# A change to a kernel

A Trainium2 kernel in raw Bass. Each change is traced through the code before it is run; then its result is given, and at the end why.

## The inputs

From the reference program:

~~~python
kernel_name = 'mk_adj_ffn_d1_adj_r2_d27da9'
~~~

The reference program's inputs, by name, type and shape:

~~~text
x: float32 [64, 128, 256]
adj: int32 [128, 128]
L0_gnn_W: float32 [256, 128]
L0_gnn_a: float32 [2, 128, 1]
L0_ffn_gate_w: float32 [16, 256]
L0_ffn_expert_bias: float32 [16]
L0_ffn_shared_gate_up: float32 [512, 256]
L0_ffn_shared_down: float32 [256, 256]
L0_ffn_expert_gate_up: float32 [16, 512, 256]
L0_ffn_expert_down: float32 [16, 256, 256]
~~~

## The kernel

This version passes the check below. Parts that the changes do not touch are left out, as marked.

~~~python
from contextlib import ExitStack
import concourse.bass as bass
from concourse import mybir
ALU = mybir.AluOpType
ACT = mybir.ActivationFunctionType
AX_X = mybir.AxisListType.X
F32 = mybir.dt.float32
F32R = mybir.dt.float32r
BF16 = mybir.dt.bfloat16
I32 = mybir.dt.int32
U32 = mybir.dt.uint32
P = 128
TILES = 64
TOKENS = TILES * P
D = 256
KD = D // P
O = 128
FF = 256
KF = FF // P
E = 16
TOP = 3
EPS = 1e-5
SLOPE = 0.2
NEG = -1e9
GS = 4
GROUPS = TILES // GS
REGION = TOKENS + P
TAG, GATE = D, D + E
ROW = D + 2 * E
LIST_ROWS = E * REGION + P
NO_ROW = 4 * TOKENS * TOP
SLOTS = (TOKENS * TOP + E * (P - 1)) // P
SLOTS += -SLOTS % 4
WIDE = 2 * FF
WX = KD * WIDE + KF * D
RING = 4
C_ID, C_LOW = 0, P
C_IOTA = 2 * P
C_BASE = C_IOTA + E
C_TAG = C_BASE + E
# ... lines 41 to 48 stand in the diff
    c = np.zeros((P, C_ALL), np.float32)
    p = np.arange(P)
    c[:, C_ID:C_ID + P] = np.eye(P)
    c[:, C_LOW:C_LOW + P] = p[:, None] < p[None, :]
    c[:, C_IOTA:C_IOTA + E] = np.arange(E)
    c[:, C_BASE:C_BASE + E] = np.arange(E) * REGION
    c[:, C_TAG:C_TAG + GS] = TOP * (P * np.arange(GS)[None, :] + p[:, None]) - 1
# ... lines 56 to 61 stand in the diff
        def sb(name, shape, dt):
            return ctx.enter_context(nc.sbuf_tensor(name, shape, dt))
        def sem(name):
            return ctx.enter_context(nc.semaphore(name))
        def wait(eng, s, value):
            if not (isinstance(value, int) and value <= 0):
                eng.wait_ge(s, value)
        def wait_alone(eng, s, value):
            value = value if isinstance(value, int) else eng.to_reg(value)
            eng.wait_ge(s_const, 16 * CONSTS)
            eng.wait_ge(s, value)
        lists = nc.dram_tensor("lists", [LIST_ROWS, ROW], F32).ap()
        split_w = nc.dram_tensor("split_w", [E, P, 2, WX], F32).ap()
        routed = nc.dram_tensor("routed", [TOKENS * TOP, D], F32).ap()
        routed_t = routed.rearrange("(t p k) d -> t p (k d)", p=P, k=TOP)
        X1 = sb("X1", [P, TILES, D], F32)
        ln2 = sb("ln2", [P, TILES, 2], F32)
        cs = sb("cs", [P, C_ALL], F32)
# ... lines 80 to 86 stand in the diff
        ats = sb("ats", [P, 2], F32)
        gws = sb("gws", [P, KD, E], F32)
        bias_s = sb("bias_s", [P, E], F32)
        adj_i = sb("adj_i", [P, P], I32)
# ... lines 91 to 93 left out
        wst = sb("wst", [P, WX], F32)
# ... lines 95 to 99 left out
        mv2 = sb("mv2", [P, GS, 2], F32)
        nw2 = sb("nw2", [P, 5, GS], F32)
# ... lines 102 to 104 left out
        att = sb("att", [P, GS, P], F32)
# ... lines 106 to 110 left out
        x2 = [sb(f"x2_{i}", [P, GS, ROW], F32) for i in range(2)]
# ... lines 112 to 126 left out
        before = sb("before", [P, 2, E], BF16)
# ... lines 128 to 131 left out
        pos = [sb(f"pos_{i}", [P, GS * TOP], I32) for i in range(2)]
        cnt = sb("cnt", [P, E], F32)
        nti = sb("nti", [P, E], I32)
        ntf = sb("ntf", [P, E], F32)
        cum = sb("cum", [P, E], F32)
# ... lines 137 to 143 stand in the diff
        xTh = sb("xTh", [P, 2, KD, P], F32R)
        xTl = sb("xTl", [P, 2, KD, P], F32R)
        gate = sb("gate", [P, 2, FF], F32)
        hid = sb("hid", [P, 2, FF], F32)
        hTh = sb("hTh", [P, 2, KF, P], F32R)
        hTl = sb("hTl", [P, 2, KF, P], F32R)
        ysb = [sb(f"ysb_{i}", [P, D], F32) for i in range(4)]
        yr = ring[:, 0].rearrange("p h c -> p (h c)").bitcast(F32).rearrange("p (u c) -> p u c", u=4)
        bank = [ctx.enter_context(nc.psum_tensor(f"bank{i}", [P, 512], F32)) for i in range(8)]
        p_t = bank[0:2]
        p_h = bank[2:4]
        p_n, p_pt, p_o = bank[4], bank[5], bank[6]
        p_lg = bank[7][:, 0:GS * E]
        p_rk = bank[7][:, 256:256 + GS * E]
        p_xT, p_gu, p_hT, p_y = bank[0:2], bank[2:4], bank[4:6], bank[6:8]
        s_const = sem("const_loaded")
        s_x = [sem(f"x_loaded{i}") for i in range(2)]
        s_wa = sem("wa_product")
        s_prep = sem("vector_prepared")
        s_win = sem("weights_in")
        s_whi = sem("weights_high")
# ... lines 165 to 168 left out
        s_ex2 = sem("guess2_steps")
        s_xn1 = sem("xn1_ready")
        s_t1 = sem("xn1_transposed")
        s_xnT = sem("xnT_ready")
# ... lines 173 to 184 stand in the diff
        s_ez = sem("exp_logits")
        s_rt = sem("route_steps")
        s_rk = sem("ranks")
        s_pos = sem("position_steps")
        s_scat = [sem(f"scattered{i}") for i in range(2)]
        s_cnt = sem("counts")
        s_tb = sem("table_steps")
        s_rows = sem("table_rows")
        s_pad = [sem(f"padded{i}") for i in range(2)]
        s_xl = [sem(f"list_tile_loaded{i}") for i in range(4)]
        s_w = sem("expert_weights_loaded")
        s_xsh = sem("shared_tile_ready")
        s_tx = sem("tile_transposed")
        s_xh = sem("tile_high")
        s_xlo = sem("tile_low")
        s_gu = sem("gate_up")
        s_sg = sem("gate_ready")
        s_hid = sem("hidden_ready")
        s_th = sem("hidden_transposed")
        s_hh = sem("hidden_high")
        s_hl = sem("hidden_low")
        s_dn = sem("down")
        s_y = sem("result_ready")
        s_dest = sem("dest_ready")
        s_ys = [sem(f"result_scattered{i}") for i in range(4)]
        s_yl = [sem(f"routed_loaded{i}") for i in range(4)]
        s_acc = sem("routed_added")
        s_fin = sem("tile_finished")
        s_store = sem("stored")
# ... lines 214 to 225 stand in the diff
                return None
            return n + lag, (p + lag) % 2, r + (p + lag) // 2
        def stages(eng, *parts):
            def step(n, p, r):
                for lag, part in parts:
                    g = ahead(n, p, r, lag)
                    if g is not None:
                        part(*g)
# ... lines 234 to 242 stand in the diff
                body(j, j % 4, j // 4, j < SLOTS)
            with eng.Fori(SLOTS // 4 + 1, total // 4 - 1) as i:
                for u in range(4):
                    body(4 * i + u, u, i, False)
            for j in range(total - 4, total + 1):
                body(j, j % 4, j // 4, False)
        def kind(j, in_b, lag):
            if not isinstance(j, int):
                return "list" if in_b else "shared"
            return "list" if 0 <= j + lag < SLOTS else "shared" if SLOTS <= j + lag < SLOTS + TILES else None
        block = ctx.enter_context(nc.Block())
        @block.sync
        def _(sp):
            for dst, src in ((cs[:], consts), (wts[:], wt), (ats[:], at), (gws[:], gate_wt), (bias_s[:], bias),
                             (adj_i[:], adj), (wext[:, :, 0:O], w)):
                sp.dma_start(dst, src).then_inc(s_const, 16)
            def load_x(c, p, r):
                wait(sp, s_x[p], 16 * r)
                sp.dma_start(X1[:, bass.ds(4 * c, 4), :], xg[bass.ds(c, 1)].squeeze(0)).then_inc(s_x[p], 16)
            def load_weights(m):
                wait(sp, s_wlo, m)
                sp.dma_start(wst[:], weights[bass.ds(m, 1)].squeeze(0)).then_inc(s_win, 16)
            def store_weights(e, p, r):
                sp.wait_ge(s_whi, e + 2)
                sp.wait_ge(s_wlo, e + 2)
                sp.dma_start(split_w[bass.ds(e, 1)].squeeze(0), ring[:, p].bitcast(F32)).then_inc(s_wout[p], 16)
# ... lines 269 to 277 left out
            stages(sp, (0, expert_weights))
            sp.wait_ge(s_rows, 1)
            pad = cs[:, C_PAD:C_PAD + ROW]
            sp.dma_start(lists[E * REGION:E * REGION + P, :], pad).then_inc(s_pad[0], 16)
            for e in range(0, E, 2):
                c = sp.value_load(counts_i[0:1, e:e + 1], min_val=0, max_val=TOKENS)
                sp.dma_start(lists[bass.ds(c + e * REGION, P), :], pad).then_inc(s_pad[0], 16)
            sp.wait_ge(s_wout[0], 16 * (E // 2))
            sp.wait_ge(s_wout[1], 16 * (E // 2))
            for e in range(RING - 1):
                wait(sp, s_w, 16 * e)
                sp.dma_start(ring[:, e].bitcast(F32), split_w[e]).then_inc(s_w, 16)
            sp.wait_ge(s_scat[0], 16 * GROUP_SCATTERS * (GROUPS // 2))
            sp.wait_ge(s_scat[1], 16 * GROUP_SCATTERS * (GROUPS // 2))
# ... lines 292 to 298 stand in the diff
                with sp.If(first == 1):
                    e = sp.value_load(table[0:1, 0, bass.ds(j, 1)], min_val=0, max_val=E - RING)
                    sp.wait_ge(s_dn, j)
                    sp.wait_ge(s_w, 16 * (e + RING - 1))
                    sp.dma_start(ring[:, bass.ds((e + RING - 1) % RING, 1)].squeeze(1).bitcast(F32),
                                 split_w[bass.ds(e + RING - 1, 1)].squeeze(0)).then_inc(s_w, 16)
                with sp.Else():
                    pass
            for j in range(3):
# ... lines 308 to 322 stand in the diff
                            sp.wait_ge(s_ys[i], 16 * (SLOTS // 4))
                    wait(sp, s_fin, 2 * (j - SLOTS - 3) - 1)
                    sp.dma_start(yr[:, u], routed_t[bass.ds(j - SLOTS, 1)].squeeze(0)).then_inc(s_yl[u], 16)
                if kind(j, in_b, -4) == "shared":
                    sp.wait_ge(s_fin, 2 * (j - SLOTS - 3))
                    sp.dma_start(out[bass.ds(j - SLOTS - 4, 1)].squeeze(0),
                                 X1[:, bass.ds(j - SLOTS - 4, 1)].squeeze(1)).then_inc(s_store, 16)
            each_tile(sp, step_b)
            for t in range(TILES - 3, TILES):
                sp.wait_ge(s_fin, 2 * t + 2)
                sp.dma_start(out[t], X1[:, t]).then_inc(s_store, 16)
            sp.wait_ge(s_store, 16 * TILES)
        @block.gpsimd
        def _(pool):
            def scatter(a, p, r):
                wait_alone(pool, s_pos, POS_STEPS * a + POS_STEPS)
                for j in range(GS):
                    for k in range(TOP):
                        i = TOP * j + k
                        nc.gpsimd.indirect_dma_start(
                            out=lists, out_offset=bass.IndirectOffsetOnAxis(ap=pos[p][:, i:i + 1], axis=0),
                            in_=x2[p][:, j, :], in_offset=None).then_inc(s_scat[p], 16)
            stages(pool, (0, scatter))
            def take_dest(j, u, r):
                wait_alone(pool, s_xl[u], 16 * r + 16)
                wait(pool, s_ys[u], 16 * r)
                e = pool.value_load(table[0:1, 0, bass.ds(j, 1)], min_val=0, max_val=E - 1)
                nc.gpsimd.tensor_copy(dest[u][:], xs[u][:, bass.ds(e + TAG, 1)])
                nc.gpsimd.tensor_copy(gate_j[u][:], xs[u][:, bass.ds(e + GATE, 1)]).then_inc(s_dest, 1)
            def scatter_y(j, u):
                wait_alone(pool, s_y, j + 1)
                pool.wait_ge(s_dest, j + 1)
# ... lines 355 to 358 left out
            def add_routed(t, u, r0):
                pool.wait_ge(s_yl[u], 16 * r0 + 16)
                for k in range(1, TOP):
                    if k > 1:
                        pool.wait_ge(s_acc, (TOP - 1) * t + k - 1)
                    nc.gpsimd.tensor_tensor(yr[:, u, 0:D], yr[:, u, 0:D], yr[:, u, k * D:(k + 1) * D],
                                            ALU.add).then_inc(s_acc, 1)
            pool.wait_ge(s_rows, 1)
# ... lines 367 to 377 left out
        def _(act):
            nc.scalar.preload_act_table_set("natural_log_exp_and_others")
            act.wait_ge(s_const, 16 * CONSTS)
            def split_high(m, p, r):
                act.wait_ge(s_win, 16 * m + 16)
                if isinstance(m, int) and m == 0:
                    nc.scalar.activation(shared[:, 0], wst[:], ACT.Copy).then_inc(s_whi, 1)
                    return
                wait(act, s_wout[p], 16 * r)
                nc.scalar.activation(ring[:, p, 0], wst[:], ACT.Copy).then_inc(s_whi, 1)
            def guess(steps, ln_steps, count, nw, g):
# ... lines 389 to 391 left out
                nc.scalar.activation(nw[:, 2], nw[:, 1], ACT.Exp, scale=-0.5).then_inc(steps, 1)
            def guess1(g, p, r):
                guess(s_ex1, s_ln1, LN1_STEPS * g + 3, nw1, g)
            def guess2(b, p, r):
                guess(s_ex2, s_x1, X1_STEPS * b + 5, nw2, b)
            def exp_logits(a, p, r):
# ... lines 398 to 403 stand in the diff
                for j in range(GS):
                    last = nc.scalar.activation(prob[:, j], att[:, j], ACT.Exp, bias=nmax[:, j:j + 1],
                                                accum_out=psums[:, j:j + 1])
                last.then_inc(s_exp, 1)
            def norm1(c, p, r):
                act.wait_ge(s_ln1, LN1_STEPS * c + LN1_STEPS)
                wait(act, s_t1, c - 1)
                for j in range(GS):
                    last = nc.scalar.activation(xn1[:, p, j], X1[:, bass.ds(4 * c + j, 1)].squeeze(1), ACT.Identity,
                                                bias=ln1[:, p, j, 1:2], scale=ln1[:, p, j, 0:1])
                last.then_inc(s_xn1, 1)
            def copy_probT(b, p, r):
                act.wait_ge(s_tp, b + 1)
                wait(act, s_out, b)
                nc.scalar.activation(probT[:].rearrange("p j e -> p (j e)"), p_pt[:], ACT.Copy).then_inc(s_pT, 1)
            def copy_xnT(c, p, r):
                act.wait_ge(s_t1, c + 1)
                wait(act, s_h, c)
                nc.scalar.activation(xnT[:, 0], p_t[0][:], ACT.Copy)
                nc.scalar.activation(xnT[:, 1], p_t[1][:], ACT.Copy).then_inc(s_xnT, 1)
            def copy_h(c, p, r):
                act.wait_ge(s_h, c + 1)
                wait(act, s_out, c - 1)
                wait(act, s_x1, X1_STEPS * (c - 2) + 2)
                for i in range(2):
# ... lines 429 to 434 stand in the diff
                nc.scalar.activation(x2T[:, 0], p_t[0][:], ACT.Copy)
                nc.scalar.activation(x2T[:, 1], p_t[1][:], ACT.Copy).then_inc(s_x2T, 1)
# ... lines 437 to 461 stand in the diff
                wait(act, s_ys[u], 16 * r)
                act.wait_ge(s_dest, j + 1)
                nc.scalar.activation(ysb[u][:], p_y[u % 2][:, 0:D], ACT.Copy, scale=gate_j[u][:, 0:1]).then_inc(s_y, 1)
            def norm_shared(j, u):
                t = j - SLOTS
                wait(act, s_tx, j - 3)
                if isinstance(j, int) and j < SLOTS + 4:
                    act.wait_ge(s_dest, j - 3)
                nc.scalar.activation(xs[u][:, 0:D], X1[:, bass.ds(t, 1)].squeeze(1), ACT.Identity,
                                     bias=ln2[:, bass.ds(t, 1), 1], scale=ln2[:, bass.ds(t, 1), 0]).then_inc(s_xsh, 1)
            tile_high(0, 0)
            tile_high(1, 1)
            def step_b(j, u, r, in_b):
                if kind(j, in_b, -1):
# ... lines 476 to 486 left out
        def _(dve):
            dve.wait_ge(s_const, 16 * CONSTS)
            nc.vector.tensor_copy(low_ones[:, 0:P], cs[:, C_LOW:C_LOW + P])
            nc.vector.memset(low_ones[:, P:2 * P], 1.0)
            nc.vector.memset(before[:, 0], 0.0)
            nc.vector.tensor_copy(tagbase[:], cs[:, C_TAG:C_TAG + GS])
            nc.vector.tensor_scalar(mask[:], adj_i[:], -1.0, 1.0, ALU.mult, ALU.add).then_inc(s_prep, 1)
            dve.wait_ge(s_prep, 1)
            nc.vector.tensor_scalar(mask[:], mask[:], NEG, None, ALU.mult).then_inc(s_prep, 1)
            dve.wait_ge(s_wa, 1)
            nc.vector.tensor_copy(wext[:, :, O:O + 2],
                                  p_h[0][:, 0:2 * KD].rearrange("p (k c) -> p k c", k=KD)).then_inc(s_prep, 1)
            def split_low(m, p):
                dve.wait_ge(s_whi, m + 1)
                first = isinstance(m, int) and m == 0
# ... lines 502 to 518 stand in the diff
                at0 = LN1_STEPS * c
                for j in range(GS):
                    last = nc.vector.bn_stats(st[:, j], X1[:, bass.ds(4 * c + j, 1)].squeeze(1))
                last.then_inc(s_ln1, 1)
                wait_alone(dve, s_ln1, at0 + 1)
# ... lines 524 to 526 left out
                dve.wait_ge(s_ln1, at0 + 2)
                nc.vector.tensor_scalar(nw1[:, 0], mv[:, :, 1], EPS, None, ALU.add).then_inc(s_ln1, 1)
            def newton(steps, at0, nw, mean, scale, shift):
                nc.vector.scalar_tensor_tensor(nw[:, 3], nw[:, 0], -0.5, nw[:, 2], ALU.mult, ALU.mult).then_inc(steps, 1)
                dve.wait_ge(steps, at0 + 1)
                nc.vector.tensor_tensor(nw[:, 4], nw[:, 3], nw[:, 2], ALU.mult).then_inc(steps, 1)
                dve.wait_ge(steps, at0 + 2)
                nc.vector.scalar_tensor_tensor(scale, nw[:, 4], 1.5, nw[:, 2], ALU.add, ALU.mult).then_inc(steps, 1)
                dve.wait_ge(steps, at0 + 3)
                nc.vector.scalar_tensor_tensor(shift, mean, -1.0, scale, ALU.mult, ALU.mult).then_inc(steps, 1)
            def newton1(c, p, r):
                dve.wait_ge(s_ex1, 2 * c + 2)
                wait(dve, s_xn1, c - 1)
                newton(s_ln1, LN1_STEPS * c + 3, nw1, mv[:, :, 0], ln1[:, p, :, 0], ln1[:, p, :, 1])
            def add_graph(b, p, r):
                dve.wait_ge(s_out, b + 1)
                at0 = X1_STEPS * b
                nc.vector.reciprocal(rsum[:], psums[:]).then_inc(s_x1, 1)
                dve.wait_ge(s_x1, at0 + 1)
                for j in range(GS):
                    xt = X1[:, bass.ds(4 * b + j, 1), 0:O].squeeze(1)
                    nc.vector.scalar_tensor_tensor(xt, p_o[:, j * O:(j + 1) * O], rsum[:, j:j + 1], xt,
                                                   ALU.mult, ALU.add)
                xh = X1[:, bass.ds(4 * b, GS), O:D]
                nc.vector.tensor_tensor(xh, xh, hsb[:, p, :, 0:O], ALU.add).then_inc(s_x1, 1)
                wait_alone(dve, s_x1, at0 + 2)
                for j in range(GS):
                    last = nc.vector.bn_stats(st2[:, j], X1[:, bass.ds(4 * b + j, 1)].squeeze(1))
                last.then_inc(s_x1, 1)
                wait_alone(dve, s_x1, at0 + 3)
                for j in range(GS):
                    last = nc.vector.bn_aggr(mv2[:, j], st2[:, j])
# ... lines 559 to 576 stand in the diff
                nc.vector.tensor_scalar(aff1[:], ez[:], 1.0, None, ALU.add).then_inc(s_rt, 1)
                dve.wait_ge(s_rt, at0 + 1)
                nc.vector.reciprocal(aff[:], aff1[:]).then_inc(s_rt, 1)
                dve.wait_ge(s_rt, at0 + 2)
                nc.vector.tensor_tensor(score[:], aff[:], bias_s[:].unsqueeze(1).to_broadcast([P, GS, E]),
                                        ALU.add).then_inc(s_rt, 1)
                wait_alone(dve, s_rt, at0 + 3)
# ... lines 584 to 586 left out
                wait_alone(dve, s_rt, at0 + 4)
# ... lines 588 to 590 left out
                dve.wait_ge(s_rt, at0 + 5)
                nc.vector.tensor_copy(topf[:], topi[:, :, 0:TOP]).then_inc(s_rt, 1)
                dve.wait_ge(s_rt, at0 + 6)
# ... lines 594 to 598 left out
                dve.wait_ge(s_rt, at0 + 7)
                with nc.allow_low_precision("zeros and ones"):
                    nc.vector.tensor_reduce(taken[:], onehot[:].rearrange("p j k e -> p j e k"), AX_X,
                                            ALU.add).then_inc(s_rt, 1)
                dve.wait_ge(s_rt, at0 + 8)
                nc.vector.tensor_tensor(sel[:], taken[:], aff[:], ALU.mult)
                nc.vector.scalar_tensor_tensor(tag1[:], onehot[:, :, 2], 2.0, taken[:], ALU.mult,
                                               ALU.add).then_inc(s_rt, 1)
                dve.wait_ge(s_rt, at0 + 9)
                nc.vector.tensor_tensor(tag2[:], tag1[:], onehot[:, :, 1], ALU.add)
                nc.vector.tensor_reduce(den[:, 0], sel[:], AX_X, ALU.add).then_inc(s_rt, 1)
                dve.wait_ge(s_rt, at0 + 10)
                nc.vector.tensor_tensor(x2[p][:, :, TAG:GATE], tag2[:],
                                        tagbase[:].unsqueeze(2).to_broadcast([P, GS, E]), ALU.add)
                nc.vector.tensor_scalar(den[:, 1], den[:, 0], 1e-9, None, ALU.add).then_inc(s_rt, 1)
                dve.wait_ge(s_rt, at0 + 11)
# ... lines 615 to 617 left out
                dve.wait_ge(s_rt, at0 + 12)
                with nc.allow_low_precision("whole numbers up to 64"):
                    nc.vector.tensor_tensor(before[:, 1 - p], before[:, p], newly[:], ALU.add)
                nc.vector.tensor_tensor(x2[p][:, :, GATE:ROW], aff[:], den[:, 2].unsqueeze(2).to_broadcast([P, GS, E]),
                                        ALU.mult).then_inc(s_rt, 1)
            def positions(a, p, r):
                at0 = POS_STEPS * a
                dve.wait_ge(s_rk, a + 1)
                nc.vector.tensor_tensor(rankb[:], p_rk.rearrange("p (j e) -> p j e", j=GS),
                                        cs[:, C_BASE:C_BASE + E].unsqueeze(1).to_broadcast([P, GS, E]),
                                        ALU.add).then_inc(s_pos, 1)
                dve.wait_ge(s_pos, at0 + 1)
                for j in range(GS):
                    last = nc.vector.tensor_tensor(selpos[:, j], onehot[:, j],
                                                   rankb[:, j].unsqueeze(1).to_broadcast([P, TOP, E]), ALU.mult)
                last.then_inc(s_pos, 1)
                dve.wait_ge(s_pos, at0 + 2)
                nc.vector.tensor_reduce(posf[:], selpos[:], AX_X, ALU.add).then_inc(s_pos, 1)
                dve.wait_ge(s_pos, at0 + 3)
                nc.vector.tensor_copy(pos[p][:], posf[:].rearrange("p j k -> p (j k)")).then_inc(s_pos, 1)
# ... lines 638 to 645 stand in the diff
            nc.vector.tensor_scalar(ntf[:], cnt[:], 1.0 / P, (P - 1) / 2 / P, ALU.mult, ALU.add).then_inc(s_tb, 1)
            nc.vector.tensor_copy(counts_i[:], cnt[0:1, :])
            dve.wait_ge(s_tb, 2)
# ... lines 649 to 652 left out
            nc.vector.tensor_tensor_scan(cum[:], cs[:, C_ONE:C_ONE + E], ntf[:], 0.0, ALU.mult, ALU.add)\
                .then_inc(s_tb, 1)
            dve.wait_ge(s_tb, 5)
            jt = cs[:, C_TILE:C_TILE + 2]
# ... lines 657 to 666 stand in the diff
            nc.vector.tensor_tensor(ej[:, 3], jt, ej[:, 1], ALU.is_equal)
            nc.vector.tensor_scalar(ej[:, 4], ej[:, 0], float(REGION), None, ALU.mult)
            nc.vector.tensor_scalar(ej[:, 6], ej[:, 0], float(E - RING), None, ALU.is_le)
            nc.vector.tensor_scalar(tv[:, 0], ej[:, 0], float(E - 1), None, ALU.min).then_inc(s_tb, 1)
            dve.wait_ge(s_tb, 9)
            nc.vector.scalar_tensor_tensor(ej[:, 5], ej[:, 2], float(P), ej[:, 4], ALU.mult, ALU.add)
            nc.vector.tensor_tensor(tv[:, 2], ej[:, 3], ej[:, 6], ALU.mult).then_inc(s_tb, 1)
            dve.wait_ge(s_tb, 10)
# ... lines 675 to 681 stand in the diff
                                        xTh[:, u % 2].rearrange("p k t -> p (k t)").bitcast(F32),
                                        ALU.subtract).then_inc(s_xlo, 1)
            def hidden_low(j, u):
                dve.wait_ge(s_hh, j + 1)
                nc.vector.tensor_tensor(hTl[:, u % 2].rearrange("p k t -> p (k t)"), p_hT[u % 2][:, 0:FF],
                                        hTh[:, u % 2].rearrange("p k t -> p (k t)").bitcast(F32),
# ... lines 688 to 694 stand in the diff
                t = j - SLOTS
                xt = X1[:, bass.ds(t, 1)].squeeze(1)
                dve.wait_ge(s_acc, (TOP - 1) * (t + 1))
                dve.wait_ge(s_xsh, t + 1)
                nc.vector.tensor_tensor(xt, yr[:, u, 0:D], xt, ALU.add).then_inc(s_fin, 1)
                dve.wait_ge(s_fin, 2 * t + 1)
                dve.wait_ge(s_dn, j + 1)
                nc.vector.tensor_tensor(xt, p_y[u % 2][:, 0:D], xt, ALU.add).then_inc(s_fin, 1)
            tile_low(0, 0)
            tile_low(1, 1)
            def step_b(j, u, r, in_b):
                if kind(j, in_b, -1):
# ... lines 707 to 709 left out
                if kind(j, in_b, 2):
                    tile_low(j + 2, (u + 2) % 4)
                if kind(j, in_b, -1) == "shared":
# ... lines 713 to 715 left out
        def _(pe):
            pe.wait_ge(s_const, 16 * CONSTS)
            for k in range(KD):
                last = nc.tensor.matmul(p_h[0][:, 2 * k:2 * k + 2], wts[:, k * P:(k + 1) * P], ats[:],
                                        start=True, stop=True)
            last.then_inc(s_wa, 1)
# ... lines 722 to 728 stand in the diff
                    last = nc.tensor.matmul(dst, ident, hsb[:, p, j, O:O + 1].to_broadcast([P, P]),
                                            start=False, stop=True)
                last.then_inc(s_nb, 1)
            def transpose_prob(b, p, r):
                pe.wait_ge(s_exp, b + 1)
                wait(pe, s_pT, b)
                for j in range(GS):
                    last = nc.tensor.transpose(p_pt[:, j * P:(j + 1) * P], prob[:, j], ident)
# ... lines 737 to 743 stand in the diff
                        last = nc.tensor.transpose(p_t[k][:, j * P:(j + 1) * P], xn1[:, p, j, k * P:(k + 1) * P], ident)
                last.then_inc(s_t1, 1)
            def attend(b, p, r):
                pe.wait_ge(s_pT, b + 1)
                wait(pe, s_x1, X1_STEPS * (b - 1) + 2)
                for j in range(GS):
                    last = nc.tensor.matmul(p_o[:, j * O:(j + 1) * O], probT[:, j], hsb[:, p, j, 0:O],
                                            start=True, stop=True)
                last.then_inc(s_out, 1)
            def ranks(a, p, r):
                pe.wait_ge(s_rt, ROUTE_STEPS * a + 8)
                nc.tensor.matmul(p_rk, lower, taken[:].rearrange("p j e -> p (j e)"), start=True, stop=False)
                for j in range(GS - 1):
                    n = GS - 1 - j
                    nc.tensor.matmul(p_rk[:, (j + 1) * E:].rearrange("p (j e) -> p j e", j=n), ones,
                                     taken[:, j:j + 1].to_broadcast([P, n, E]), start=False, stop=False)
                nc.tensor.matmul(p_rk.rearrange("p (j e) -> p j e", j=GS), ones,
                                 before[:, p:p + 1].to_broadcast([P, GS, E]), start=False, stop=True).then_inc(s_rk, 1)
            def project(c, p, r):
                pe.wait_ge(s_xnT, c + 1)
                wait(pe, s_hsb, c)
                for j in range(GS):
                    for k in range(KD):
                        last = nc.tensor.matmul(p_h[j // 2][:, (j % 2) * (O + 2):(j % 2 + 1) * (O + 2)],
                                                xnT[:, k, j * P:(j + 1) * P], wext[:, k],
# ... lines 769 to 776 stand in the diff
                last.then_inc(s_t2, 1)
            def logits(b, p, r):
                pe.wait_ge(s_x2T, b + 1)
                wait(pe, s_ez, b)
                for j in range(GS):
                    for k in range(KD):
# ... lines 783 to 798 stand in the diff
                if what == "list":
# ... lines 800 to 853 stand in the diff
    import numpy as np
    import concourse.bacc as bacc
    from concourse.bass_utils import run_bass_kernel_spmd
# ... lines 857 to 859 left out
    gate_up = np.concatenate([np.asarray(L0_ffn_shared_gate_up)[None], np.asarray(L0_ffn_expert_gate_up)])
    down = np.concatenate([np.asarray(L0_ffn_shared_down)[None], np.asarray(L0_ffn_expert_down)])
    weights = np.concatenate([chunks(gate_up.transpose(0, 2, 1)), chunks(down.transpose(0, 2, 1))], axis=2)
    w = np.asarray(L0_gnn_W)
    arrays = {
        "x": np.asarray(x),
        "adj": np.asarray(adj),
# ... lines 867 to 881 left out
~~~

## The check

Each version is built for the chip and then run in the instruction-level simulator with its race detector on. The run must end, and the outputs must be finite and agree with the reference within bounds. A version can fail by a data race, a semaphore race, a deadlock, NaN or inf, wrong values, a read of memory that it has not written, or a refusal by the build. The simulator fills memory that was never written with NaN and refuses most reads of bytes that still belong to an earlier tile.

## Change 1, to the kernel above

~~~diff
--- before.py
+++ after.py
@@ -41,8 +41,9 @@
 C_TILE = C_TAG + GS
 C_PAD = C_TILE + 2
 C_ONE = C_PAD + ROW
-C_ALL = C_ONE + E
-LN1_STEPS, ATT_STEPS, X1_STEPS, ROUTE_STEPS, POS_STEPS = 7, 4, 10, 13, 4
+C_MOVE = C_ONE + E
+C_ALL = C_MOVE + E
+LN1_STEPS, ATT_STEPS, X1_STEPS, ROUTE_STEPS, POS_STEPS = 7, 3, 9, 13, 4
 GROUP_SCATTERS = GS * TOP
 def constants():
     import numpy as np
@@ -56,6 +57,8 @@
     c[:, C_TILE:C_TILE + 2] = P * np.arange(2)[None, :] + p[:, None]
     c[:, C_PAD + TAG:C_PAD + GATE] = NO_ROW
     c[:, C_ONE:C_ONE + E] = 1.0
+    place = 2 * WX * (np.arange(E + 1) % RING)
+    c[:, C_MOVE:C_MOVE + E] = place[1:] - place[:-1]
     return c
 def build(nc, x, adj, w, wt, at, gate_wt, bias, weights, consts, out):
     with ExitStack() as ctx:
@@ -80,7 +83,7 @@
         ident = cs[:, C_ID:C_ID + P]
         ring = sb("ring", [P, RING, 2, WX], F32R)
         shared = sb("shared", [P, 2, WX], F32R)
-        table = sb("table", [1, 3, 2 * P], I32)
+        table = sb("table", [1, 4, 2 * P], I32)
         counts_i = sb("counts_i", [1, E], I32)
         wext = sb("wext", [P, KD, O + 2], F32)
         wts = sb("wts", [P, D], F32)
@@ -137,7 +140,8 @@
         ended = sb("ended", [P, 2, E], F32)
         tmp2 = sb("tmp2", [P, 2, E], F32)
         ej = sb("ej", [P, 8, 2], F32)
-        tv = sb("tv", [P, 3, 2], F32)
+        tv = sb("tv", [P, 4, 2], F32)
+        tmp3 = sb("tmp3", [P, 2, E], F32)
         xs = [sb(f"xs_{i}", [P, ROW], F32) for i in range(4)]
         gate_j = [sb(f"gate_j_{i}", [P, 1], F32) for i in range(4)]
         dest = [sb(f"dest_{i}", [P, 1], I32) for i in range(4)]
@@ -173,12 +177,14 @@
         s_h = sem("h_product")
         s_hsb = sem("h_ready")
         s_nb = sem("neighbour_rows")
+        s_slope = sem("scores_sloped")
         s_att = sem("attention_steps")
         s_exp = sem("prob_ready")
         s_tp = sem("prob_transposed")
         s_pT = sem("probT_ready")
         s_out = sem("attended")
         s_x1 = sem("x1_steps")
+        s_x2 = sem("x2_ready")
         s_t2 = sem("x2_transposed")
         s_x2T = sem("x2T_ready")
         s_lg = sem("logits")
@@ -214,12 +220,12 @@
         CONSTS = 7
         xg = x.rearrange("(g j) p d -> g p j d", j=GS)
         def each_group(eng, body):
-            for n in range(-3, 3):
+            for n in range(-4, 2):
                 body(n, n % 2, n // 2)
             with eng.Fori(1, (GROUPS - 4) // 2) as i:
+                body(2 * i, 0, i)
                 body(2 * i + 1, 1, i)
-                body(2 * i + 2, 0, i + 1)
-            for n in range(GROUPS - 3, GROUPS):
+            for n in range(GROUPS - 4, GROUPS):
                 body(n, n % 2, n // 2)
         def ahead(n, p, r, lag):
             if isinstance(n, int) and not 0 <= n + lag < GROUPS:
@@ -234,9 +240,9 @@
             each_group(eng, step)
         def each_tile(eng, body):
             total = SLOTS + TILES
-            for j in range(0, 4):
+            for j in range(0, 8):
                 body(j, j % 4, j // 4, True)
-            with eng.Fori(1, SLOTS // 4 - 1) as i:
+            with eng.Fori(2, SLOTS // 4 - 1) as i:
                 for u in range(4):
                     body(4 * i + u, u, i, True)
             for j in range(SLOTS - 4, SLOTS + 4):
@@ -292,7 +298,11 @@
             sp.wait_ge(s_pad[0], 16 * (E // 2 + 1))
             sp.wait_ge(s_pad[1], 16 * (E // 2))
             def load_tile(j, u):
+                e = sp.value_load(table[0:1, 0, bass.ds(j, 1)], min_val=0, max_val=E - 1)
                 row = sp.value_load(table[0:1, 1, bass.ds(j, 1)], min_val=0, max_val=E * REGION)
+                wait(sp, s_tx, j - 3)
+                wait(sp, s_dest, j - 3)
+                sp.wait_ge(s_w, 16 * (e + 1))
                 sp.dma_start(xs[u][:], lists[bass.ds(row, P), :]).then_inc(s_xl[u], 16)
             def next_expert(j):
                 first = sp.value_load(table[0:1, 2, bass.ds(j, 1)], min_val=0, max_val=1)
@@ -308,15 +318,13 @@
                 load_tile(j, j)
             def step_b(j, u, r, in_b):
                 ahead = 3
-                if kind(j, in_b, ahead) == "list":
-                    wait(sp, s_tx, j)
-                    wait(sp, s_dest, j)
-                    load_tile(j + ahead, (u + ahead) % 4)
                 if isinstance(j, int) and j == 0:
                     sp.wait_ge(s_w, 16 * (RING - 1))
                     sp.dma_start(ring[:, RING - 1].bitcast(F32), split_w[RING - 1]).then_inc(s_w, 16)
                 elif kind(j, in_b, 0) == "list":
                     next_expert(j)
+                if kind(j, in_b, ahead) == "list":
+                    load_tile(j + ahead, (u + ahead) % 4)
                 if kind(j, in_b, 0) == "shared":
                     if isinstance(j, int) and j == SLOTS:
                         for i in range(4):
@@ -398,6 +406,9 @@
                 act.wait_ge(s_lg, a + 1)
                 wait(act, s_rt, ROUTE_STEPS * (a - 1) + 1)
                 nc.scalar.activation(ez[:].rearrange("p j e -> p (j e)"), p_lg, ACT.Exp, scale=-1.0).then_inc(s_ez, 1)
+            def slope(b, p, r):
+                act.wait_ge(s_nb, b + 1)
+                nc.scalar.activation(att[:].rearrange("p j n -> p (j n)"), p_n[:], ACT.Copy, scale=SLOPE).then_inc(s_slope, 1)
             def exp_scores(b, p, r):
                 act.wait_ge(s_att, ATT_STEPS * b + ATT_STEPS)
                 wait(act, s_tp, b)
@@ -429,6 +440,14 @@
                     last = nc.scalar.activation(hsb[:, p, 2 * i:2 * i + 2],
                                                 p_h[i][:, 0:2 * (O + 2)].rearrange("p (j n) -> p j n", j=2), ACT.Copy)
                 last.then_inc(s_hsb, 1)
+            def norm2(b, p, r):
+                act.wait_ge(s_x1, X1_STEPS * b + X1_STEPS)
+                wait(act, s_scat[p], 16 * GROUP_SCATTERS * r)
+                for j in range(GS):
+                    t = 4 * b + j
+                    last = nc.scalar.activation(x2[p][:, j, 0:D], X1[:, bass.ds(t, 1)].squeeze(1), ACT.Identity,
+                                                bias=ln2[:, bass.ds(t, 1), 1], scale=ln2[:, bass.ds(t, 1), 0])
+                last.then_inc(s_x2, 1)
             def copy_x2T(b, p, r):
                 act.wait_ge(s_t2, b + 1)
                 wait(act, s_lg, b)
@@ -437,25 +456,22 @@
             def split_next(n, p, r):
                 split_high(n + 1, p, r)
             split_high(0, 0, 0)
-            stages(act, (0, copy_x2T), (2, norm1), (0, exp_logits), (1, exp_scores), (2, copy_xnT), (3, guess1),
-                   (1, copy_probT), (2, copy_h), (0, split_next), (1, guess2))
+            stages(act, (2, slope), (3, norm1), (1, guess2), (3, copy_xnT), (2, exp_scores), (3, copy_h), (2, copy_probT),
+                   (1, norm2), (1, copy_x2T), (4, guess1), (0, split_next), (1, exp_logits))
             act.wait_ge(s_rows, 1)
             for e in range(1, E, 2):
                 c = act.value_load(counts_i[0:1, e:e + 1], min_val=0, max_val=TOKENS)
                 act.dma_start(lists[bass.ds(c + e * REGION, P), :], cs[:, C_PAD:C_PAD + ROW]).then_inc(s_pad[1], 16)
             def tile_high(j, u):
                 act.wait_ge(s_tx, j + 1)
-                wait(act, s_gu, j - 1)
                 nc.scalar.activation(xTh[:, u % 2].rearrange("p k t -> p (k t)"), p_xT[u % 2][:, 0:D],
                                      ACT.Copy).then_inc(s_xh, 1)
             def hidden_high(j, u):
                 act.wait_ge(s_th, j + 1)
-                wait(act, s_dn, j - 1)
                 nc.scalar.activation(hTh[:, u % 2].rearrange("p k t -> p (k t)"), p_hT[u % 2][:, 0:FF],
                                      ACT.Copy).then_inc(s_hh, 1)
             def silu(j, u):
                 act.wait_ge(s_gu, j + 1)
-                wait(act, s_hid, j - 1)
                 nc.scalar.activation(gate[:, u % 2], p_gu[u % 2][:, 0:FF], ACT.Silu).then_inc(s_sg, 1)
             def result(j, u, r):
                 act.wait_ge(s_dn, j + 1)
@@ -502,17 +518,14 @@
                 dst = shared if first else ring[:, p]
                 nc.vector.tensor_tensor(dst[:, 1], wst[:], dst[:, 0].bitcast(F32), ALU.subtract).then_inc(s_wlo, 1)
             def attention(b, p, r):
-                dve.wait_ge(s_nb, b + 1)
-                wait(dve, s_exp, b)
+                dve.wait_ge(s_slope, b + 1)
                 at0 = ATT_STEPS * b
                 pn = p_n[:].rearrange("p (j n) -> p j n", j=GS)
-                nc.vector.tensor_scalar(att[:], pn, SLOPE, None, ALU.mult).then_inc(s_att, 1)
+                nc.vector.tensor_tensor(att[:], att[:], pn, ALU.max).then_inc(s_att, 1)
                 dve.wait_ge(s_att, at0 + 1)
-                nc.vector.tensor_tensor(att[:], att[:], pn, ALU.max).then_inc(s_att, 1)
-                dve.wait_ge(s_att, at0 + 2)
                 nc.vector.tensor_tensor(att[:], att[:], mask[:].unsqueeze(1).to_broadcast([P, GS, P]),
                                         ALU.add).then_inc(s_att, 1)
-                dve.wait_ge(s_att, at0 + 3)
+                dve.wait_ge(s_att, at0 + 2)
                 nc.vector.tensor_reduce(nmax[:], att[:], AX_X, ALU.max, negate=True).then_inc(s_att, 1)
             def stats1(c, p, r):
                 wait_alone(dve, s_x[p], 16 * r + 16)
@@ -559,18 +572,10 @@
                 last.then_inc(s_x1, 1)
                 dve.wait_ge(s_x1, at0 + 4)
                 nc.vector.tensor_scalar(nw2[:, 0], mv2[:, :, 1], EPS, None, ALU.add).then_inc(s_x1, 1)
-            def norm2(b, p, r):
+            def newton2(b, p, r):
                 dve.wait_ge(s_ex2, 2 * b + 2)
-                at0 = X1_STEPS * b + 5
-                newton(s_x1, at0, nw2, mv2[:, :, 0], ln2[:, bass.ds(4 * b, GS), 0], ln2[:, bass.ds(4 * b, GS), 1])
-                dve.wait_ge(s_x1, at0 + 4)
-                wait(dve, s_scat[p], 16 * GROUP_SCATTERS * r)
-                for j in range(GS):
-                    t = 4 * b + j
-                    last = nc.vector.tensor_scalar(x2[p][:, j, 0:D], X1[:, bass.ds(t, 1)].squeeze(1),
-                                                   ln2[:, bass.ds(t, 1), 0], ln2[:, bass.ds(t, 1), 1],
-                                                   ALU.mult, ALU.add)
-                last.then_inc(s_x1, 1)
+                newton(s_x1, X1_STEPS * b + 5, nw2, mv2[:, :, 0], ln2[:, bass.ds(4 * b, GS), 0],
+                       ln2[:, bass.ds(4 * b, GS), 1])
             def route(a, p, r):
                 at0 = ROUTE_STEPS * a
                 dve.wait_ge(s_ez, a + 1)
@@ -638,8 +643,8 @@
             def split_next(n, p, r):
                 split_low(n + 1, p)
             split_low(0, 0)
-            stages(dve, (1, attention), (3, stats1), (0, route), (3, newton1), (1, add_graph), (0, positions),
-                   (0, split_next), (1, norm2))
+            stages(dve, (1, add_graph), (2, attention), (0, route), (1, newton2), (4, stats1),
+                   (0, positions), (0, split_next), (4, newton1))
             dve.wait_ge(s_cnt, 1)
             nc.vector.tensor_copy(cnt[:], bank[7][:, 0:E]).then_inc(s_tb, 1)
             dve.wait_ge(s_tb, 1)
@@ -657,10 +662,13 @@
             nc.vector.tensor_tensor(ended[:], cum[:].unsqueeze(1).to_broadcast([P, 2, E]),
                                     jt.unsqueeze(2).to_broadcast([P, 2, E]), ALU.is_le).then_inc(s_tb, 1)
             dve.wait_ge(s_tb, 6)
+            nc.vector.tensor_tensor(tmp3[:], ended[:], cs[:, C_MOVE:C_MOVE + E].unsqueeze(1).to_broadcast([P, 2, E]),
+                                    ALU.mult)
             nc.vector.tensor_reduce(ej[:, 0], ended[:], AX_X, ALU.add)
             nc.vector.tensor_tensor(tmp2[:], ended[:], ntf[:].unsqueeze(1).to_broadcast([P, 2, E]),
                                     ALU.mult).then_inc(s_tb, 1)
             dve.wait_ge(s_tb, 7)
+            nc.vector.tensor_reduce(tv[:, 3], tmp3[:], AX_X, ALU.add)
             nc.vector.tensor_reduce(ej[:, 1], tmp2[:], AX_X, ALU.add).then_inc(s_tb, 1)
             dve.wait_ge(s_tb, 8)
             nc.vector.tensor_tensor(ej[:, 2], jt, ej[:, 1], ALU.subtract)
@@ -675,7 +683,7 @@
             nc.vector.tensor_scalar(tv[:, 1], ej[:, 5], float(E * REGION), None, ALU.min).then_inc(s_tb, 1)
             dve.wait_ge(s_tb, 12)
             nc.vector.tensor_copy(table[:, 0:2].rearrange("p v j -> p (v j)"), bank[6][0:1, :])
-            nc.vector.tensor_copy(table[:, 2], bank[5][0:1, 0:2 * P]).then_inc(s_rows, 1)
+            nc.vector.tensor_copy(table[:, 2:4].rearrange("p v j -> p (v j)"), bank[5][0:1, :]).then_inc(s_rows, 1)
             def tile_low(j, u):
                 dve.wait_ge(s_xh, j + 1)
                 nc.vector.tensor_tensor(xTl[:, u % 2].rearrange("p k t -> p (k t)"), p_xT[u % 2][:, 0:D],
@@ -688,7 +696,6 @@
                                         ALU.subtract).then_inc(s_hl, 1)
             def multiply(j, u):
                 dve.wait_ge(s_sg, j + 1)
-                wait(dve, s_th, j - 1)
                 nc.vector.tensor_tensor(hid[:, u % 2], p_gu[u % 2][:, FF:WIDE], gate[:, u % 2],
                                         ALU.mult).then_inc(s_hid, 1)
             def finish(j, u):
@@ -722,7 +729,7 @@
             pe.wait_ge(s_prep, 3)
             def score_sums(b, p, r):
                 pe.wait_ge(s_hsb, b + 1)
-                wait(pe, s_att, ATT_STEPS * (b - 1) + 2)
+                wait(pe, s_att, ATT_STEPS * (b - 1) + 1)
                 for j in range(GS):
                     dst = p_n[:, j * P:(j + 1) * P]
                     nc.tensor.matmul(dst, hsb[:, p, j, O + 1:O + 2].to_broadcast([P, P]), ident, start=True, stop=False)
@@ -737,7 +744,7 @@
                 last.then_inc(s_tp, 1)
             def transpose_xn1(c, p, r):
                 pe.wait_ge(s_xn1, c + 1)
-                wait(pe, s_x2T, c - 1)
+                wait(pe, s_x2T, c - 2)
                 wait(pe, s_xnT, c)
                 for k in range(KD):
                     for j in range(GS):
@@ -769,8 +776,7 @@
                                                 start=(k == 0), stop=(k == KD - 1))
                 last.then_inc(s_h, 1)
             def transpose_x2(b, p, r):
-                pe.wait_ge(s_x1, X1_STEPS * b + X1_STEPS)
-                pe.wait_ge(s_xnT, b + 2) if not isinstance(b, int) or b < GROUPS - 1 else None
+                pe.wait_ge(s_x2, b + 1)
                 for k in range(KD):
                     for j in range(GS):
                         last = nc.tensor.transpose(p_t[k][:, j * P:(j + 1) * P], x2[p][:, j, k * P:(k + 1) * P], ident)
@@ -783,16 +789,17 @@
                         last = nc.tensor.matmul(p_lg[:, j * E:(j + 1) * E], x2T[:, k, j * P:(j + 1) * P], gws[:, k],
                                                 start=(k == 0), stop=(k == KD - 1))
                 last.then_inc(s_lg, 1)
-            stages(pe, (1, score_sums), (0, transpose_x2), (0, logits), (2, transpose_xn1), (1, transpose_prob),
-                   (2, project), (1, attend), (0, ranks))
+            stages(pe, (2, score_sums), (3, transpose_xn1), (3, project), (2, transpose_prob),
+                   (0, ranks), (2, attend), (1, transpose_x2), (1, logits))
             pe.wait_ge(s_rt, ROUTE_STEPS * GROUPS)
             pe.wait_ge(s_pos, POS_STEPS * GROUPS)
             nc.tensor.matmul(bank[7][:, 0:E], ones, before[:, GROUPS % 2], start=True, stop=True).then_inc(s_cnt, 1)
             pe.wait_ge(s_tb, 11)
-            for v in range(3):
+            for v in range(4):
                 for h in range(2):
-                    dst = bank[6][0:1, v * 2 * P + h * P:v * 2 * P + h * P + P] if v < 2 else bank[5][0:1, h * P:h * P + P]
-                    last = nc.tensor.matmul(dst, tv[:, v, h:h + 1], ident, start=True, stop=True)
+                    at0 = (v % 2) * 2 * P + h * P
+                    last = nc.tensor.matmul(bank[6 - v // 2][0:1, at0:at0 + P], tv[:, v, h:h + 1], ident,
+                                            start=True, stop=True)
             last.then_inc(s_tb, 1)
             pe.wait_ge(s_rows, 1)
             def transpose_tile(j, u, r, what):
@@ -800,54 +807,57 @@
                     pe.wait_ge(s_xl[u], 16 * r + 16)
                 else:
                     pe.wait_ge(s_xsh, j - SLOTS + 1)
-                wait(pe, s_xlo, j - 1)
                 for k in range(KD):
                     last = nc.tensor.transpose(p_xT[u % 2][:, k * P:(k + 1) * P], xs[u][:, k * P:(k + 1) * P], ident)
                 last.then_inc(s_tx, 1)
-            def expert(j, what):
+            ring_w = ring[:].rearrange("p r h c -> p (r h c)")
+            places = [pe.alloc_register(f"place{i}") for i in range(4)]
+            def load_place(j, u):
+                pe.reg_load(places[u], table[0:1, 3, bass.ds(j, 1)])
+            def product(dst, xh, xl, u, what, at0, width, first, last_one):
                 if what == "shared":
-                    return shared[:, 0], shared[:, 1]
-                e = pe.value_load(table[0:1, 0, bass.ds(j, 1)], min_val=0, max_val=E - 1)
-                pe.wait_ge(s_w, 16 * (e + 1))
-                slot = bass.ds(e % RING, 1)
-                return ring[:, slot, 0].squeeze(1), ring[:, slot, 1].squeeze(1)
-            def products(dst, xh, xl, wh, wl, width, at0, n):
-                for k in range(n):
-                    cols = slice(at0 + k * width, at0 + (k + 1) * width)
-                    nc.tensor.matmul(dst, xh[:, k], wh[:, cols], start=(k == 0), stop=False)
-                    nc.tensor.matmul(dst, xh[:, k], wl[:, cols], start=False, stop=False)
-                    last = nc.tensor.matmul(dst, xl[:, k], wh[:, cols], start=False, stop=(k == n - 1))
-                return last
-            def gate_up(j, u, what):
-                wh, wl = expert(j, what)
-                pe.wait_ge(s_xlo, j + 1)
-                wait(pe, s_hid, j - 1)
-                products(p_gu[u % 2][:, 0:WIDE], xTh[:, u % 2], xTl[:, u % 2], wh, wl, WIDE, 0, KD).then_inc(s_gu, 1)
+                    wh, wl = (shared[:, h, at0:at0 + width] for h in range(2))
+                else:
+                    place = pe.snap(places[u], min_val=0, max_val=(RING - 1) * 2 * WX)
+                    wh, wl = (ring_w[:, bass.ds(place + (h * WX + at0), width)] for h in range(2))
+                nc.tensor.matmul(dst, xh, wh, start=first, stop=False)
+                nc.tensor.matmul(dst, xl, wh, start=False, stop=False)
+                return nc.tensor.matmul(dst, xh, wl, start=False, stop=last_one)
+            def gate_up(j, u, what, k):
+                if k == 0:
+                    pe.wait_ge(s_xlo, j + 1)
+                last = product(p_gu[u % 2][:, 0:WIDE], xTh[:, u % 2, k], xTl[:, u % 2, k], u, what, k * WIDE, WIDE,
+                               k == 0, k == KD - 1)
+                if k == KD - 1:
+                    last.then_inc(s_gu, 1)
             def transpose_hidden(j, u):
                 pe.wait_ge(s_hid, j + 1)
-                wait(pe, s_hl, j - 1)
                 for k in range(KF):
                     last = nc.tensor.transpose(p_hT[u % 2][:, k * P:(k + 1) * P], hid[:, u % 2, k * P:(k + 1) * P], ident)
                 last.then_inc(s_th, 1)
-            def down(j, u, what, before_that):
-                wh, wl = expert(j, what)
+            def down(j, u, what):
                 pe.wait_ge(s_hl, j + 1)
-                if before_that == "list":
-                    wait(pe, s_y, j - 1)
-                elif before_that == "shared":
-                    wait(pe, s_fin, 2 * (j - 1 - SLOTS))
-                products(p_y[u % 2][:, 0:D], hTh[:, u % 2], hTl[:, u % 2], wh, wl, D, KD * WIDE, KF).then_inc(s_dn, 1)
+                for k in range(KF):
+                    last = product(p_y[u % 2][:, 0:D], hTh[:, u % 2, k], hTl[:, u % 2, k], u, what,
+                                   KD * WIDE + k * D, D, k == 0, k == KF - 1)
+                last.then_inc(s_dn, 1)
+            load_place(0, 0)
             transpose_tile(0, 0, 0, "list")
             transpose_tile(1, 1, 0, "list")
             def step_b(j, u, r, in_b):
+                what = kind(j, in_b, 0)
+                if what:
+                    gate_up(j, u, what, 0)
                 if kind(j, in_b, -1):
                     transpose_hidden(j - 1, (u - 1) % 4)
-                if kind(j, in_b, 0):
-                    gate_up(j, u, kind(j, in_b, 0))
+                if what:
+                    gate_up(j, u, what, 1)
                 if kind(j, in_b, 2):
                     transpose_tile(j + 2, (u + 2) % 4, r + (u + 2) // 4, kind(j, in_b, 2))
+                if kind(j, in_b, 1) == "list":
+                    load_place(j + 1, (u + 1) % 4)
                 if kind(j, in_b, -1):
-                    down(j - 1, (u - 1) % 4, kind(j, in_b, -1), kind(j, in_b, -3))
+                    down(j - 1, (u - 1) % 4, kind(j, in_b, -1))
             each_tile(pe, step_b)
 def kernel(x, adj, L0_gnn_W, L0_gnn_a, L0_ffn_gate_w, L0_ffn_expert_bias, L0_ffn_shared_gate_up,
            L0_ffn_shared_down, L0_ffn_expert_gate_up, L0_ffn_expert_down):
~~~

### Trace

1. Hunks in order.
- `C_MOVE` is added to `cs`. `ATT_STEPS` becomes 3 and `X1_STEPS` 9.
- `table` and `tv` gain a fourth row, and `tmp3` is new.
- `s_slope` and `s_x2` are new.
- `each_group` starts at -4. `each_tile` peels 8 tiles.
- SP: `load_tile` gains the `s_tx`, `s_dest` and `s_w` waits and now follows `next_expert`.
- ACT: `slope` (bank 4 to `att`) and `norm2` (X1 to `x2`) are new, the stage order changes, and `tile_high`, `hidden_high` and `silu` each lose a wait.
- DVE: the slope step and the `x2` writes of `norm2` go, stages are reordered, a place row is computed, and `multiply` loses a wait.
- PE: stages are reordered, `table` takes four rows through banks 6 and 5, weight places sit in registers, `gate_up` is split by k, and several waits are gone.

2. Loop cover. GROUPS is 16. The prologue gives -4..1, `Fori(1, 6)` gives 2..11 (the old cover only fits an exclusive end), and the tail gives 12..15. The largest lag is 4, so 11 + 4 = 15 is legal. SLOTS is 208: the tiles are 0..7, then i = 2..50 gives 8..203, then 204 onward. Nothing is missed.

3. Does `slope(b)` overwrite `att` too early? Its last reader is `exp_scores(b-1)`, which waited for `s_att` 3b; `slope(b)` waits for `s_nb` b+1 from `score_sums(b)`, which PE issues after `transpose_prob(b-1)` and its wait for `s_exp` b. `nmax` is rewritten only after `s_slope` b+1. `psums` is read by `add_graph(b-1)`, ahead of `attention(b)` on DVE, and `exp_scores(b)` waits for 3b+3. For bank 4, `score_sums(b)` waits for 3(b-1)+1, the `max` that reads `p_n` last. Closed.

4. LayerNorm 2. `add_graph` makes five increments and `newton` four, total 9. `norm2(b)` waits for 9b+9. `x2[p]` is guarded by `s_scat[p]` at 192r. `route(b)` writes the tag columns without its own scatter wait, but `s_ez` b+1 comes from `exp_logits(b)`, after `norm2(b)` on ACT. The scatter reaches `norm2` through `s_pos`, `s_rk`, `s_rt` and `s_ez`.

5. Banks 0 and 1, step n. `transpose_xn1(n+3)` waits for `s_x2T` n+1, the copy of group n. `transpose_x2(n+1)` lost the `s_xnT` wait, but `project(n+3)` on PE already waited for `s_xnT` n+4. At the tail no such copy exists. Closed.

6. Deadlock over one middle step, n = 5. PE runs score 7, xn1 8, project 8, prob 7, ranks 5, attend 7, x2 6, logits 6. ACT runs slope 7, norm1 8, guess2 6, xnT 8, exp 7, h 8, probT 7, norm2 6, x2T 6, guess1 9, split_next 5, exp_logits 6. DVE runs add_graph 6, attention 7, route 5, newton2 6, stats1 9, positions 5, split_next 5, newton1 9. Attend 6 is from step 4, so add_graph starts. Route 5 has `s_ez` 6 from step 4. Ranks 5 needs `s_rt` 73. Every wait points backward, with no cycle. SP's grouped body is partly left out.

7. Bank 7 holds both `p_lg` (columns 0..63) and `p_rk` (256..319). Before the change DVE issued `positions(n)` ahead of `norm2(n+1)`, so the path `s_x1`, `transpose_x2(n+1)`, `s_x2T`, `logits(n+1)` put the bank-7 write after the `p_rk` read. Is that order kept? At n = 5, `logits(6)` waits for `s_x2T` 7 and `s_ez` 6. `s_x2T` 7 needs `s_t2` 7, then `s_x2` 7, then `s_x1` 63, which is the last increment of `newton2(6)`. In the new DVE order `newton2` is before `stats1` and `positions(5)`.

8. Other edges into `logits(6)` are checked. `attend(7)` needs `s_pT` 8 and `s_x1` 56, `ranks(5)` needs `s_rt` 73, and ACT's `norm1(8)` needs `newton1(8)`, which ended step 4. None includes the first instruction of `positions(5)`. So after `ranks(5)` raises `s_rk` to 6, DVE's read of `p_rk` and PE's write of `p_lg` share a bank and all quadrants with no order. `exp_logits(6)` on ACT also reads that bank unordered with it. The Trainium skill's PSUM page says two engines on one bank and quadrant collide at disjoint columns too, reads against reads included. The columns differ, so no byte is shared: the fault is a bank conflict.

9. Does timing keep them apart? After `newton2`, DVE has four `bn_stats` of 256 elements and the aggregates, while the other path has four activations, eight transposes and two 512-wide copies. The read probably comes first, but nothing guarantees it. An order-based check sees the gap; one based on simulated overlap may not.

10. Tile phase removals.
- `tile_high(j)`: `s_tx` j+1 follows `gate_up(j-2)` on PE, and matmuls complete in program order.
- `transpose_tile(j)`: `gate_up(j-2, 0)` already waited for `s_xlo` j-1.
- `silu(j)` and the `p_gu` write: `transpose_hidden(j-2)` waited for `s_hid` j-1 one step earlier.
- `multiply(j)`: `s_sg` j+1 follows that transpose.
- `hidden_high(j)` and `transpose_hidden(j)`: `down(j-2)` precedes in PE step j-1, having waited for `s_hl` j-1.
- `down(j)` over `p_y`: for a list tile j-2 it depends on `result(j-2)` preceding `hidden_high(j)`; the ACT step body is left out.

11. Weight places. 2·WX = 3072. The prefix sum of `C_MOVE` over ended experts gives 3072·(e % 4). Expert 5 gives 3072. Spare slots with e = 16 give 0, an initialised ring slot, and their rows carry `NO_ROW`. The largest slice end is 9216 + 1536 + 1536 = 12288, the row length. `load_place(j+1)` fills register (j+1)%4, which `down` last uses two steps later and which is reloaded four steps later. `tmp3` and `tv[:, 3]` sit before their `s_tb` increments. Rows 2 and 3 go to bank 5, columns 0..511.

12. `s_w`. `load_tile(j)` waits for 16(e+1) before the list DMA, so `s_xl` carries the weight order to PE. Tile 3 loads after the j = 0 fourth weight load, and `next_expert(j)` now precedes `load_tile(j+3)`. Each weight load waits for the earlier one, so no increments mix.

13. Weighing. The one fault found is the lost order in bank 7 between `positions(n)` and `logits(n+1)` or `exp_logits(n+1)`, from the first groups onward. It is possible rather than certain in time, so a pass remains plausible. The forecast is a PSUM bank conflict reported as a data race.

Verdict before the run: it fails with a data race (chance of passing: 46 in 100).

### Result

The version failed with a data race.

~~~text
PsumBankConflict: PSUM bank conflict (core 0): PE WRITE(bank7) and the earlier DVE READ(bank7) both use PSUM bank 7, partitions 0-31, and nothing orders them: the earlier instruction is DVE instruction #145 and engine PE is only synchronized with DVE instructions through #135.
Prior Instruction I-4084 : DVE TensorTensor wait:S[ranks]>=1 out=[dt.float32@rankb_set:[[64, 128], [1, 64]]] in=[dt.float32@bank7_set+256:[[512, 128], [1, 64]], dt.float32@cs_set+272:[[614, 128], [0, 4], [1, 16]]] op=AluOpType.add  update:S[position_steps]++1
Current Instruction I-5660 :  PE Matmult wait:S[exp_logits]>=1 out=[dt.float32@bank7_set:[[512, 128], [1, 16]]] in=[dt.float32@gws_set:[[32, 128], [1, 16]], dt.float32@x2T_set:[[1024, 128], [1, 128]]] start_tensor_calc=True stop_tensor_calc=False tile_size=(128, 128) tile_position=(0, 0) 
~~~

## Trying a fix

Steps 7 and 8 found it. I-4084 is the `p_rk` read in `positions(0)`, instruction #145; I-5660 is `logits(1)`, waiting for `exp_logits` 1. PE knows DVE only through #135. `logits(b)` needs the first `s_pos` count of `positions(b - 1)`, which orders `exp_logits(b)` too.

~~~diff
--- before.py
+++ after.py
@@ -785,4 +785,5 @@
                 pe.wait_ge(s_x2T, b + 1)
                 wait(pe, s_ez, b)
+                wait(pe, s_pos, POS_STEPS * (b - 1) + 1)
                 for j in range(GS):
                     for k in range(KD):
~~~

Count 4(b-1)+1 is raised by the `p_rk` read itself, so the bank-7 write and the later ACT read both follow it. For b = 0 the wait drops out. In step n, `positions(n)` needs `ranks(n)`, which PE issues before `logits(n+1)`, so no cycle appears in the printed stages. Later `s_pos` increments follow the counted one. The remaining risks are the left-out SP grouped body and a tile-phase fault that the first error hid. Chance of passing: 80 in 100.

The patched version passed the check.

The patched version passed, which confirms the missing order; the new count orders exactly the conflicting read and, through `s_lg`, the read in `exp_logits(b)`. It cures the fault, though it was not run on a chip. It gives up the overlap of `logits(n+1)` with `stats1(n+4)` and the first instruction of `positions(n)`. Placing `(0, positions)` before `(1, newton2)` is another possible repair, not run. No cycle through the left-out SP body showed.

## Why change 1 failed

The deciding rule, from the message and the PSUM page, goes by bank and quadrant: disjoint columns do not help. Before the change `positions(n)` preceded `norm2(n+1)` on DVE, and `s_x1` then covered its read.

A chip has no such order either in the failing version. If the accesses overlap, the PSUM page gives `PSUM_COLLISION`, status 1004 and wrong data in the read. Whether they overlap there was not run.

The trace in hindsight. The forecast was right. Steps 7 and 8 decided it, and both hold. The trace worked at n = 5 with `s_x1` 63; the message shows the same pair at n = 0.

The result settles step 9's doubt about the checker: it reported missing order, not simulated overlap. It leaves the guess about chip timing open. The `exp_logits` read that step 8 adds is not in the message; the patched version orders it too, since `exp_logits(b)` waits for `logits(b)`. Step 6 for SP and step 10 for `result` against `hidden_high` rested on lines left out.

To carry over. When pipeline stages are reordered, list every pair of accesses by two engines that share a PSUM bank and quadrant, and trace the second engine's waits back to the exact instruction they cover: an access issued after that instruction on its queue is unprotected unless another wait covers it, even at disjoint columns.
